# A change to a kernel

A Trainium2 kernel in Tile. Each change is traced through the code before it is run; then its result is given, and at the end why.

## The inputs

From the reference program:

~~~python
kernel_name = 'mk_macaron_d2_jaxref_r8_be6ae6'
~~~

The reference program's inputs, by name, type and shape:

~~~text
L0_attn_x: float32 [16, 512, 128]
L0_attn_WQ: float32 [128, 128]
L0_attn_WK: float32 [128, 128]
L0_attn_WV: float32 [128, 128]
L0_ffn_Wg: float32 [128, 8]
L0_ffn_bg: float32 [8]
L0_ffn_W1: float32 [8, 128, 512]
L0_ffn_b1: float32 [8, 512]
L0_ffn_W2: float32 [8, 512, 128]
L0_ffn_b2: float32 [8, 128]
L1_attn_W_in: float32 [512, 128]
L1_attn_conv_w1: float32 [256, 4]
L1_attn_conv_b1: float32 [256]
L1_attn_conv_w2: float32 [256, 4]
L1_attn_conv_b2: float32 [256]
L1_attn_conv_gates: float32 [2]
L1_attn_W_x: float32 [96, 256]
L1_attn_W_dt: float32 [256, 64]
L1_attn_b_dt: float32 [256]
L1_attn_A_log: float32 [256, 16]
L1_attn_D_param: float32 [256]
L1_attn_W_out: float32 [128, 256]
L1_ffn_gate_w: float32 [128, 8]
L1_ffn_w1: float32 [8, 128, 512]
L1_ffn_b1: float32 [8, 512]
L1_ffn_w2: float32 [8, 512, 128]
L1_ffn_b2: float32 [8, 128]
L1_ffn_gamma: float32 [128]
L1_ffn_beta: float32 [128]
~~~

## The kernel

This version passes the check below. Parts that the changes do not touch are left out, as marked.

~~~python
import itertools
import math
from contextlib import ExitStack
import concourse.bass as bass
import concourse.tile as tile
from concourse import mybir
from concourse._compat import with_exitstack
from concourse.masks import make_identity
F32 = mybir.dt.float32
I32 = mybir.dt.int32
AF = mybir.ActivationFunctionType
ALU = mybir.AluOpType
AX = mybir.AxisListType
PSUM = bass.MemoryType.PSUM
P = 128
NB, SEQ, D = 16, 512, 128
NT = SEQ // P
NTT = NB * NT
T = NB * SEQ
E, TOPK = 8, 2
# ... lines 21 to 23 left out
CAPP = -(-CAP // SEQ) * SEQ
NHI = E * CAPP // P
NOSLOT = E * CAPP
DI, NH = 256, 2
NS = 16
RANK = 64
NCH = 2
PAD = 6
EPS = 1e-5
HIDDEN = -1e30
LEAST = -1e29
NGR = 2
NBG = NB // NGR
NTG = NBG * NT
BS = 256
LBS = 8
NJ = BS // P
NBLK = NBG * SEQ * TOPK // BS + E - 1
END = object()
@with_exitstack
def macaron_kernel(ctx: ExitStack, tc: tile.TileContext, a: dict, out: bass.AP):
    nc = tc.nc
    const = ctx.enter_context(tc.tile_pool(name="const", bufs=1))
    xpool = ctx.enter_context(tc.tile_pool(name="x", bufs=1))
    small = ctx.enter_context(tc.tile_pool(name="small", bufs=4))
    xn_p = ctx.enter_context(tc.tile_pool(name="xn", bufs=2))
    ident = const.tile([P, P], F32, name="ident")
    make_identity(nc, ident)
    mhalf = const.tile([P, NT], F32, name="mhalf")
# ... lines 53 to 77 left out
    def normalize(src, dst):
        mean = small.tile([P, NT], F32, name="mean")
        nc.vector.tensor_reduce(mean, src, AX.X, ALU.add)
        nc.vector.tensor_scalar(mean, mean, 1.0 / D, None, ALU.mult)
        nc.vector.tensor_tensor(
            dst, src, mean.unsqueeze(2).to_broadcast([P, NT, D]), ALU.subtract
        )
        nc.vector.tensor_tensor(dst, dst, dst, ALU.mult)
        rs = small.tile([P, NT], F32, name="rs")
        nc.vector.tensor_reduce(rs, dst, AX.X, ALU.add)
        nc.vector.tensor_scalar(rs, rs, 1.0 / D, EPS, ALU.mult, ALU.add)
        nc.gpsimd.tensor_tensor(rs, rs, mhalf, ALU.pow)
        for j in range(NT):
            nc.vector.tensor_scalar(
                dst[:, j, :], src[:, j, :], mean[:, j : j + 1], rs[:, j : j + 1], ALU.subtract, ALU.mult
            )
    def transpose(src, psum):
        for j in range(NT):
            nc.tensor.transpose(psum[:, j * P : (j + 1) * P], src[:, j, :], ident)
    def bc(v, n):
        return v.unsqueeze(2).to_broadcast([P, n, E])
    def route(route_p, lg, n, keep=None, mix=True):
# ... lines 100 to 111 left out
        nc.vector.tensor_tensor(p, p, bc(rc, n), ALU.mult)
        revb = rev.unsqueeze(1).to_broadcast(full)
        tops, chosen = [], []
        for k in range(TOPK):
# ... lines 116 to 118 left out
            nc.vector.tensor_tensor(c, p, bc(m, n), ALU.is_equal)
# ... lines 120 to 122 left out
            nc.vector.tensor_tensor(c, c, bc(f, n), ALU.is_equal)
            if k + 1 < TOPK:
                nc.vector.scalar_tensor_tensor(p, c, -2.0, p, ALU.mult, ALU.add)
            tops.append(m)
            chosen.append(c)
# ... lines 128 to 136 left out
        cw = tile_("cw", full)
        for k in range(TOPK):
            nc.vector.tensor_tensor(chosen[k], chosen[k], bc(tops[k], n), ALU.mult)
        nc.vector.tensor_tensor(cw, chosen[0], chosen[1], ALU.add)
        return cw, tops
    def shared_bias(xb, cw, b2, ps_t, ps_y):
        ct = ps_t.tile([P, SEQ], F32, name="ps_t")
        for j in range(NT):
            nc.tensor.transpose(ct[:E, j * P : (j + 1) * P], cw[:, j, :], ident)
        cT = small.tile([E, SEQ], F32, name="cT", bufs=2)
        nc.vector.tensor_copy(cT, ct[:E, :])
        py = ps_y.tile([P, NT, D], F32, name="ps_y")
        for j in range(NT):
            nc.tensor.matmul(py[:, j, :], cT[:, j * P : (j + 1) * P], b2, start=True, stop=True)
        nc.vector.tensor_tensor(xb, xb, py, ALU.add)
    def expert(e, xT, w, act, h_p, ps_h, ps_y):
        hT = h_p.tile([P, NF, SEQ], F32, name="hT")
        for f in range(NF):
            ph = ps_h.tile([P, SEQ], F32, name="ps_h")
            nc.tensor.matmul(ph, w["w1"][:, e, f * P : (f + 1) * P], xT, start=True, stop=True)
            nc.scalar.activation(hT[:, f, :], ph, act, bias=w["b1"][:, e, f : f + 1])
        py = ps_y.tile([P, NT, D], F32, name="ps_y")
        for j in range(NT):
            for f in range(NF):
                nc.tensor.matmul(
                    py[:, j, :],
# ... lines 163 to 167 left out
        return py
    def l0_moe(w, bg, k0, lp, h_p, route_p, dram, ps_h, ps_y, ps_t, ps_g):
        normed = dram.tile([T, D], F32, name="normed")
        outs = dram.tile([NOSLOT + 1, D], F32, name="outs")
        nc.sync.dma_start(out=outs[NOSLOT : NOSLOT + 1, :], in_=k0["zero"])
        pl = ps_g.tile([P, NTT, E], F32, name="ps_g")
        def gather(dst, src, index):
            nc.gpsimd.indirect_dma_start(
                out=dst,
                out_offset=None,
                in_=src,
                in_offset=bass.IndirectOffsetOnAxis(ap=index, axis=0),
            )
        def front(b):
            xn = xn_p.tile([P, NT, D], F32, name="xn")
            normalize(x[b], xn)
            nc.sync.dma_start(
                out=normed[b * SEQ : (b + 1) * SEQ, :].rearrange("(j p) d -> p j d", p=P), in_=xn
            )
            pt = ps_t.tile([P, SEQ], F32, name="ps_t")
            transpose(xn, pt)
            xT = lp.tile([D, SEQ], F32, name="xT")
            nc.scalar.copy(xT, pt)
            for j in range(NT):
                nc.tensor.matmul(
                    pl[:, b * NT + j, :], xT[:, j * P : (j + 1) * P], w["wg"], start=True, stop=True
                )
        slot = route_p.tile([P, TOPK, NTT], F32, name="slot")
        whole = route_p.tile([P, TOPK, NTT], I32, name="whole")
        def middle():
            lg = route_p.tile([P, NTT, E], F32, name="lg")
            nc.vector.tensor_tensor(lg, pl, bg.unsqueeze(1).to_broadcast([P, NTT, E]), ALU.add)
            def keep(chosen):
                tot = route_p.tile([P, E, TOPK, NTT], F32, name="tot")
                run = route_p.tile([P, E, TOPK, NTT], F32, name="run")
                for k, c in enumerate(chosen):
                    pt = ps_h.tile([P, NTT, E], F32, name="ps_h")
                    nc.tensor.matmul(pt, k0["ones"], c, start=True, stop=True)
                    nc.vector.tensor_copy(tot[:, :, k, :], pt.rearrange("p t e -> p e t"))
                flat = lambda t: t.rearrange("p e k t -> p (e k t)")
                nc.vector.tensor_tensor_scan(
                    flat(run), flat(k0["restart"]), flat(tot), 0.0, ALU.mult, ALU.add
                )
                nc.vector.tensor_tensor(run, run, tot, ALU.subtract)
                for k, c in enumerate(chosen):
                    pt = ps_h.tile([P, NTT, E], F32, name="ps_h")
                    nc.tensor.matmul(pt, k0["upper"], c, start=True, stop=True)
                    pos = route_p.tile([P, NTT, E], F32, name="pos")
                    nc.vector.tensor_tensor(
                        pos, pt, run[:, :, k, :].rearrange("p e t -> p t e"), ALU.add
                    )
                    nc.vector.scalar_tensor_tensor(c, pos, float(CAP), c, ALU.is_lt, ALU.mult)
                    nc.vector.tensor_tensor(
                        pos, pos, k0["base"].unsqueeze(1).to_broadcast([P, NTT, E]), ALU.add
# ... lines 222 to 225 left out
            cw, weight = route(route_p, lg, NTT, keep)
# ... lines 227 to 229 left out
            lo = route_p.tile([P, TOPK, NTT], F32, name="lo")
# ... lines 231 to 233 left out
            nc.vector.tensor_copy(lo, part)
            pg = ps_g.tile([P, NHI], F32, name="ps_g")
            for k in range(TOPK):
                for i in range(NTT):
                    row = lp.tile([P, P], F32, name="row", bufs=4)
                    nc.vector.tensor_scalar(
                        row, k0["count"][:, :P], lo[:, k, i : i + 1], None, ALU.is_equal
                    )
                    col = lp.tile([P, NHI], F32, name="col", bufs=4)
# ... lines 243 to 251 left out
            for at in range(0, NHI, NT):
                pt = ps_t.tile([P, SEQ], F32, name="ps_t")
                for j in range(NT):
                    g = lp.tile([P, D], F32, name="g", bufs=12)
                    gather(g, normed, table[:, at + j : at + j + 1])
                    nc.tensor.transpose(pt[:, j * P : (j + 1) * P], g, ident)
                xT = lp.tile([D, SEQ], F32, name="xT")
                nc.vector.tensor_copy(xT, pt)
                py = expert(at * P // CAPP, xT, w, AF.Gelu_apprx_tanh, h_p, ps_h, ps_y)
                yo = lp.tile([P, NT, D], F32, name="yo")
                nc.vector.tensor_copy(yo, py)
                nc.sync.dma_start(
                    out=outs[at * P : at * P + SEQ, :].rearrange("(j p) d -> p j d", p=P), in_=yo
                )
            return cw, weight
        def back(b, cw, weight):
            shared_bias(x[b], cw[:, b * NT : (b + 1) * NT, :], w["b2"], ps_t, ps_y)
            for j in range(NT):
                i = b * NT + j
                for k in range(TOPK):
                    g = lp.tile([P, D], F32, name="g", bufs=12)
                    gather(g, outs, whole[:, k, i : i + 1])
                    nc.vector.scalar_tensor_tensor(
                        x[b][:, j, :], g, weight[k][:, i : i + 1], x[b][:, j, :], ALU.mult, ALU.add
                    )
        return front, middle, back
    def attention(b, wa, tril, at_p, ps_h, ps_y, ps_t):
        scale = D ** -0.5
        xn = xn_p.tile([P, NT, D], F32, name="xn")
        normalize(x[b], xn)
        pt = ps_t.tile([P, SEQ], F32, name="ps_t")
        transpose(xn, pt)
        xT = at_p.tile([D, SEQ], F32, name="a_xT", bufs=1)
        nc.scalar.copy(xT, pt)
        qk = []
        for n in ("wq", "wk"):
            pq = ps_h.tile([P, SEQ], F32, name="ps_h")
            nc.tensor.matmul(pq, wa[n], xT, start=True, stop=True)
            t = at_p.tile([P, SEQ], F32, name=f"a_{n}", bufs=1)
            nc.scalar.copy(t, pq)
            qk.append(t)
        q, k = qk
        pv = ps_h.tile([P, NT, D], F32, name="ps_h")
        for j in range(NT):
            nc.tensor.matmul(pv[:, j, :], xT[:, j * P : (j + 1) * P], wa["wv"], start=True, stop=True)
        v = at_p.tile([P, NT, D], F32, name="a_v")
        nc.scalar.copy(v, pv)
        for i in range(NT):
            n = (i + 1) * P
            s = ps_h.tile([P, SEQ], F32, name="ps_h")
# ... lines 302 to 306 left out
            g = small.tile([P, 1], F32, name="a_g")
            nc.vector.tensor_reduce(g, m[:, :n], AX.X, ALU.max)
            nc.vector.tensor_scalar(g, g, LEAST, -scale, ALU.max, ALU.mult)
            pr = at_p.tile([P, SEQ], F32, name="a_p")
            z = small.tile([P, 1], F32, name="a_z")
            nc.scalar.activation(pr[:, :n], m[:, :n], AF.Exp, bias=g, scale=scale, accum_out=z)
            nc.vector.reciprocal(z, z)
            pp = ps_t.tile([P, SEQ], F32, name="ps_t")
            for j in range(i + 1):
                nc.tensor.transpose(pp[:, j * P : (j + 1) * P], pr[:, j * P : (j + 1) * P], ident)
            pT = at_p.tile([P, SEQ], F32, name="a_pT")
            nc.scalar.copy(pT[:, :n], pp[:, :n])
            po = ps_y.tile([P, D], F32, name="ps_y")
            for j in range(i + 1):
                nc.tensor.matmul(
                    po, pT[:, j * P : (j + 1) * P], v[:, j, :], start=j == 0, stop=j == i
                )
            nc.vector.scalar_tensor_tensor(x[b][:, i, :], po, z, x[b][:, i, :], ALU.mult, ALU.add)
    with ExitStack() as l0:
        wpool = l0.enter_context(tc.tile_pool(name="w_l0", bufs=1))
        dram = l0.enter_context(tc.tile_pool(name="dram", bufs=2, space=bass.MemoryType.DRAM))
        lp = l0.enter_context(tc.tile_pool(name="l0", bufs=2))
        route_p = l0.enter_context(tc.tile_pool(name="route", bufs=1))
        h_p = l0.enter_context(tc.tile_pool(name="h", bufs=2))
        at_p = l0.enter_context(tc.tile_pool(name="attn", bufs=2))
        ps_h = l0.enter_context(tc.tile_pool(name="ps_h", bufs=3, space=PSUM))
        ps_y = l0.enter_context(tc.tile_pool(name="ps_y", bufs=2, space=PSUM))
        ps_t = l0.enter_context(tc.tile_pool(name="ps_t", bufs=2, space=PSUM))
        ps_g = l0.enter_context(tc.tile_pool(name="ps_g", bufs=1, space=PSUM))
        w0 = load_experts(wpool, "l0", "L0_ffn_Wg", "L0_ffn_W1", "L0_ffn_b1", "L0_ffn_W2", "L0_ffn_b2")
        bg = load(wpool, "l0_bg", a["L0_ffn_bg"].partition_broadcast(P), [P, E])
        wa = {n: load(wpool, f"a_w{n}", a[f"L0_attn_W{n.upper()}"], [D, D]) for n in "qkv"}
        wa = {f"w{n}": t for n, t in wa.items()}
        ones = wpool.tile([P, P], F32, name="ones")
        nc.gpsimd.memset(ones, 1.0)
        tril = wpool.tile([P, P], F32, name="tril")
# ... lines 343 to 346 left out
        upper = wpool.tile([P, P], F32, name="upper")
# ... lines 348 to 351 left out
        restart = wpool.tile([P, E, TOPK, NTT], F32, name="restart")
        nc.gpsimd.memset(restart, 1.0)
        nc.gpsimd.memset(restart[:, :, 0, 0:1], 0.0)
        zero = wpool.tile([1, D], F32, name="zero")
        nc.gpsimd.memset(zero, 0.0)
        def whole_numbers(name, n, base, step, by_row):
            t = wpool.tile([P, n], I32, name=f"{name}_i")
            nc.gpsimd.iota(t, pattern=[[step, n]], base=base, channel_multiplier=by_row)
            f = wpool.tile([P, n], F32, name=name)
# ... lines 361 to 371 left out
        moe = lambda: l0_moe(w0, bg, k0, lp, h_p, route_p, dram, ps_h, ps_y, ps_t, ps_g)
        front, middle, before = moe()
        for b in range(NB):
            front(b)
        routed = middle()
        front, middle, after = moe()
        for step in range(NB + 2):
            if step < NB:
                before(step, *routed)
            if 0 <= step - 1 < NB:
                attention(step - 1, wa, tril, at_p, ps_h, ps_y, ps_t)
            if 0 <= step - 2:
                front(step - 2)
        routed = middle()
        for b in range(NB):
            after(b, *routed)
    with ExitStack() as l1:
        wpool = l1.enter_context(tc.tile_pool(name="w_mamba", bufs=1))
        dram = l1.enter_context(tc.tile_pool(name="dram1", bufs=2, space=bass.MemoryType.DRAM))
        xT_p = l1.enter_context(tc.tile_pool(name="xT1", bufs=2))
        xg_p = l1.enter_context(tc.tile_pool(name="xg", bufs=NBG))
        lg_p = l1.enter_context(tc.tile_pool(name="lg1", bufs=2))
        route_p = l1.enter_context(tc.tile_pool(name="route1", bufs=1))
# ... lines 395 to 403 stand in the diff
        gamma = load(wpool, "gamma", a["L1_ffn_gamma"], [D, 1])
        beta = load(wpool, "beta", a["L1_ffn_beta"], [D, 1])
        win = load(wpool, "win", a["L1_attn_W_in"], [D, 2 * DI])
        cw = [load(wpool, f"cw{i}", a[f"L1_attn_conv_w{i}"], [P, NH, 4]) for i in (1, 2)]
        cb = [load(wpool, f"cb{i}", a[f"L1_attn_conv_b{i}"], [P, NH]) for i in (1, 2)]
        wx = load(wpool, "wx", a["L1_attn_W_x"], [P, NH, RANK + 2 * NS])
        wdt = load(wpool, "wdt", a["L1_attn_W_dt"], [RANK, DI])
        bdt = load(wpool, "bdt", a["L1_attn_b_dt"], [P, NH])
        dp = load(wpool, "dp", a["L1_attn_D_param"], [P, NH])
        wout = load(wpool, "wout", a["L1_attn_W_out"], [P, NH, D])
        am = load(wpool, "am", a["L1_attn_A_log"], [P, NH, NS])
        nc.scalar.activation(am, am, AF.Exp)
        nc.vector.tensor_scalar(am, am, -1.0, None, ALU.mult)
        gates = load(wpool, "gates", a["L1_attn_conv_gates"].partition_broadcast(P), [P, 2])
        gm = small.tile([P, 1], F32, name="gm")
        nc.vector.tensor_reduce(gm, gates, AX.X, ALU.max)
        nc.vector.tensor_scalar(gates, gates, gm, None, ALU.subtract)
        nc.scalar.activation(gates, gates, AF.Exp)
# ... lines 422 to 431 stand in the diff
        nc.gpsimd.affine_select(
            out=upper1, in_=ones1, compare_op=ALU.is_gt, fill=0.0, base=0, pattern=[[1, P]],
            channel_multiplier=-1,
        )
        restart1 = wpool.tile([P, E, TOPK, NTG], F32, name="restart1")
        nc.gpsimd.memset(restart1, 1.0)
        nc.gpsimd.memset(restart1[:, :, 0, 0:1], 0.0)
        blk_i = wpool.tile([P, NBLK], I32, name="blk_i")
        nc.gpsimd.iota(blk_i, pattern=[[1, NBLK]], base=0, channel_multiplier=0)
        blk = wpool.tile([P, NBLK], F32, name="blk")
        nc.vector.tensor_copy(blk, blk_i)
        empty = wpool.tile([P, NJ, D], F32, name="empty")
        nc.gpsimd.memset(empty, 0.0)
        slots = []
        for g in range(NGR):
            t = dram.tile([NBLK * BS, D], F32, name=f"slots_{g}", bufs=1)
            for j in range(NBLK):
                nc.sync.dma_start(
                    out=t[j * BS : (j + 1) * BS, :].rearrange("(j p) d -> p j d", p=P), in_=empty
                )
            slots.append(t)
        def l1_moe(g, n_call):
            lg = lg_p.tile([P, NTG, E], F32, name="lg1")
            results = dram.tile([NBLK * BS, D], F32, name=f"results_{g}", bufs=2)
            st = {}
            def front(b):
                xb, at = x[b], (b - g * NBG) * NT
                stat = small.tile([P, NT, 6], F32, name="stat")
                mv = small.tile([P, NT, 2], F32, name="mv")
                for j in range(NT):
                    nc.vector.bn_stats(stat[:, j, :], xb[:, j, :])
                for j in range(NT):
                    nc.vector.bn_aggr(mv[:, j, :], stat[:, j, :])
                mean, var = mv[:, :, 0], mv[:, :, 1]
                q = small.tile([P, 2, NT], F32, name="q")
                nc.vector.tensor_scalar(q[:, 0, :], var, EPS, None, ALU.add)
                nc.vector.tensor_scalar(q[:, 1, :], var, 1.0 + EPS, EPS * EPS, ALU.mult, ALU.add)
                nc.gpsimd.tensor_tensor(q, q, mhalf2, ALU.pow)
                off = small.tile([P, 2, NT], F32, name="off")
                nc.vector.scalar_tensor_tensor(
                    off, mean.unsqueeze(1).to_broadcast([P, 2, NT]), -1.0, q, ALU.mult, ALU.mult
                )
                xn = xg_p.tile([P, NT, D], F32, name="xg")
                for j in range(NT):
                    nc.scalar.activation(
                        xn[:, j, :], xb[:, j, :], AF.Identity,
                        bias=off[:, 1, j : j + 1], scale=q[:, 1, j : j + 1],
                    )
                nc.vector.tensor_scalar(q[:, 0, :], q[:, 0, :], 0.5, 1.0, ALU.mult, ALU.add)
                nc.vector.tensor_scalar(off[:, 0, :], off[:, 0, :], 0.5, None, ALU.mult)
                for j in range(NT):
                    nc.vector.tensor_scalar(
                        xb[:, j, :], xb[:, j, :], q[:, 0, j : j + 1], off[:, 0, j : j + 1],
                        ALU.mult, ALU.add,
                    )
                pt = ps_t.tile([P, SEQ], F32, name="ps_t")
                transpose(xn, pt)
                xT = xT_p.tile([D, SEQ], F32, name="f_xT")
                nc.vector.tensor_scalar(xT, pt, gamma, beta, ALU.mult, ALU.add)
                pg = ps_t.tile([P, NT, E], F32, name="ps_t")
                for j in range(NT):
                    nc.tensor.matmul(
                        pg[:, j, :], xT[:, j * P : (j + 1) * P], wg, start=True, stop=True
                    )
                nc.vector.tensor_copy(lg[:, at : at + NT, :], pg)
                st[b] = xn
            def routes():
                whole = lg_p.tile([P, TOPK, NTG], I32, name="whole1")
                expert_of = lg_p.tile([P, NBLK], I32, name="expert_of")
                def places(chosen):
                    tot = route_p.tile([P, E, TOPK, NTG], F32, name="tot1")
                    run = route_p.tile([P, E, TOPK, NTG], F32, name="run1")
                    for k, c in enumerate(chosen):
                        pt = ps_h.tile([P, NTG, E], F32, name="ps_h")
                        nc.tensor.matmul(pt, ones1, c, start=True, stop=True)
                        nc.vector.tensor_copy(tot[:, :, k, :], pt.rearrange("p t e -> p e t"))
                    flat = lambda t: t.rearrange("p e k t -> p (e k t)")
                    nc.vector.tensor_tensor_scan(
                        flat(run), flat(restart1), flat(tot), 0.0, ALU.mult, ALU.add
                    )
                    n = route_p.tile([P, E], F32, name="n1")
                    nc.vector.tensor_scalar(
                        n, run[:, :, TOPK - 1, NTG - 1], float(BS - 1), None, ALU.add
# ... lines 515 to 523 left out
                    first = route_p.tile([P, E], F32, name="first")
                    nc.vector.tensor_tensor(first, upto, n, ALU.subtract)
                    nc.vector.tensor_scalar(first, first, float(BS), None, ALU.mult)
                    past = route_p.tile([P, NBLK, E], F32, name="past")
                    nc.vector.tensor_tensor(
                        past, upto.unsqueeze(1).to_broadcast([P, NBLK, E]),
                        blk.unsqueeze(2).to_broadcast([P, NBLK, E]), ALU.is_le,
# ... lines 531 to 534 left out
                    nc.vector.tensor_tensor(run, run, tot, ALU.subtract)
                    rf = run.rearrange("p e k t -> p e (k t)")
                    nc.vector.tensor_tensor(
                        rf, rf, first.unsqueeze(2).to_broadcast([P, E, TOPK * NTG]), ALU.add
                    )
                    slot = route_p.tile([P, TOPK, NTG], F32, name="slot1")
                    for k, c in enumerate(chosen):
                        pt = ps_h.tile([P, NTG, E], F32, name="ps_h")
                        nc.tensor.matmul(pt, upper1, c, start=True, stop=True)
                        pos = route_p.tile([P, NTG, E], F32, name="pos1")
                        nc.vector.tensor_tensor(
                            pos, pt, run[:, :, k, :].rearrange("p e t -> p t e"), ALU.add
# ... lines 547 to 550 left out
                _, weight = route(lg_p, lg, NTG, places, mix=False)
                key = f"scatter_{n_call}"
                for b in range(g * NBG, (g + 1) * NBG):
                    for j in range(NT):
                        i = (b - g * NBG) * NT + j
                        for k in range(TOPK):
                            ins = nc.gpsimd.indirect_dma_start(
                                out=slots[g],
                                out_offset=bass.IndirectOffsetOnAxis(ap=whole[:, k, i : i + 1], axis=0),
                                in_=st[b][:, j, :],
# ... lines 561 to 566 left out
                st["whole"], st["weight"], st["expert_of"] = whole, weight, expert_of
            def blocks():
                w1d, w2d = a["L1_ffn_w1"], a["L1_ffn_w2"]
                b1d, b2d = a["L1_ffn_b1"], a["L1_ffn_b2"]
                for i in range(NBLK):
                    e = nc.sync.value_load(
                        st["expert_of"][0:1, i : i + 1], min_val=0, max_val=E - 1
# ... lines 574 to 582 left out
                    nc.sync.dma_start(out=b2b, in_=b2d[one, :].to_broadcast([P, D]))
                    rows = slice(i * BS, (i + 1) * BS)
                    xs = bl_p.tile([P, NJ, D], F32, name="xs", bufs=3)
                    nc.sync.dma_start(
                        out=xs, in_=slots[g][rows, :].rearrange("(j p) d -> p j d", p=P)
                    )
                    pt = ps_t.tile([P, BS], F32, name="ps_t")
                    for j in range(NJ):
                        nc.tensor.transpose(pt[:, j * P : (j + 1) * P], xs[:, j, :], ident)
                    xT = bl_p.tile([D, BS], F32, name="bl_xT")
                    nc.vector.tensor_scalar(xT, pt, gamma, beta, ALU.mult, ALU.add)
                    hT = bl_p.tile([P, NF, BS], F32, name="hT1")
                    for f in range(0, NF, 2):
                        ph = ps_h.tile([P, 2, BS], F32, name="ps_h")
                        for o in range(2):
                            nc.tensor.matmul(
                                ph[:, o, :], w1b[:, (f + o) * P : (f + o + 1) * P], xT,
                                start=True, stop=True,
                            )
                            nc.scalar.activation(
                                hT[:, f + o, :], ph[:, o, :], AF.Gelu, bias=b1b[:, f + o : f + o + 1]
                            )
                    py = ps_y.tile([P, NJ, D], F32, name="ps_y")
                    for j in range(NJ):
                        for f in range(NF):
                            nc.tensor.matmul(
                                py[:, j, :], hT[:, f, j * P : (j + 1) * P], w2b[:, f, :],
                                start=f == 0, stop=f == NF - 1,
                            )
                    yo = bl_p.tile([P, NJ, D], F32, name="yo1", bufs=3)
                    nc.vector.tensor_tensor(
                        yo, py, b2b.unsqueeze(1).to_broadcast([P, NJ, D]), ALU.add
                    )
                    nc.sync.dma_start(
                        out=results[rows, :].rearrange("(j p) d -> p j d", p=P), in_=yo
                    )
                    yield
            def back(b):
                for j in range(NT):
                    i = (b - g * NBG) * NT + j
                    for k in range(TOPK):
                        gt = bl_p.tile([P, D], F32, name="gt", bufs=12)
                        nc.gpsimd.indirect_dma_start(
                            out=gt,
                            out_offset=None,
                            in_=results,
                            in_offset=bass.IndirectOffsetOnAxis(
                                ap=st["whole"][:, k, i : i + 1], axis=0
                            ),
                        )
                        nc.vector.scalar_tensor_tensor(
                            x[b][:, j, :], gt, st["weight"][k][:, i : i + 1], x[b][:, j, :],
                            ALU.mult, ALU.add,
# ... lines 636 to 797 stand in the diff
    import numpy as np
    from concourse.bass_utils import run_bass_kernel_spmd
    def turned(w):
        return w.T
    def halves(w):
        return np.moveaxis(w.reshape(NH, P, *w.shape[1:]), 0, 1)
    layout = {
        "L0_attn_WQ": turned,
        "L0_attn_WK": turned,
        "L0_attn_WV": turned,
        "L0_ffn_bg": lambda w: w.reshape(1, E),
        "L1_attn_W_in": turned,
        "L1_attn_conv_gates": lambda w: w.reshape(1, 2),
        "L1_attn_W_x": lambda w: halves(w.T),
        "L1_attn_W_dt": turned,
        "L1_attn_W_out": lambda w: halves(w.T),
        "L1_ffn_gamma": lambda w: w.reshape(D, 1),
        "L1_ffn_beta": lambda w: w.reshape(D, 1),
    }
    for n in ("conv_w1", "conv_w2", "conv_b1", "conv_b2", "b_dt", "A_log", "D_param"):
        layout[f"L1_attn_{n}"] = halves
# ... lines 819 to 828 left out
    out = nc.dram_tensor("out_0", (NB, SEQ, D), F32, kind="ExternalOutput").ap()
# ... lines 830 to 833 left out
~~~

## The check

Each version is built for the chip and then run in the instruction-level simulator with its race detector on. The run must end, and the outputs must be finite and agree with the reference within bounds. A version can fail by a data race, a semaphore race, a deadlock, NaN or inf, wrong values, a read of memory that it has not written, or a refusal by the build. The simulator fills memory that was never written with NaN and refuses most reads of bytes that still belong to an earlier tile. Tile gives a tile its slot at its first write; tiles of one tag take their slots in the order in which the code first writes them, while other ready work may be reordered; a deadlock over slots is found when the kernel is built.

## Change 1, to the kernel above

~~~diff
--- before.py
+++ after.py
@@ -395,9 +395,11 @@
         we_p = l1.enter_context(tc.tile_pool(name="we", bufs=3))
         bl_p = l1.enter_context(tc.tile_pool(name="bl", bufs=2))
         m_p = l1.enter_context(tc.tile_pool(name="mamba", bufs=1))
-        s_p = l1.enter_context(tc.tile_pool(name="scan", bufs=2))
-        ps_h = l1.enter_context(tc.tile_pool(name="ps_h1", bufs=3, space=PSUM))
-        ps_y = l1.enter_context(tc.tile_pool(name="ps_y1", bufs=2, space=PSUM))
+        bc_p = l1.enter_context(tc.tile_pool(name="bc", bufs=3))
+        s_p = l1.enter_context(tc.tile_pool(name="scan", bufs=4))
+        ps_h = l1.enter_context(tc.tile_pool(name="ps_h1", bufs=2, space=PSUM))
+        ps_y = l1.enter_context(tc.tile_pool(name="ps_y1", bufs=1, space=PSUM))
+        ps_a = l1.enter_context(tc.tile_pool(name="ps_a", bufs=2, space=PSUM))
         ps_t = l1.enter_context(tc.tile_pool(name="ps_t1", bufs=1, space=PSUM))
         ps_s = l1.enter_context(tc.tile_pool(name="ps_s", bufs=1, space=PSUM))
         wg = load(wpool, "l1_wg", a["L1_ffn_gate_w"], [D, E])
@@ -422,10 +424,6 @@
         nc.vector.tensor_reduce(gm, gates, AX.X, ALU.add)
         nc.vector.reciprocal(gm, gm)
         nc.vector.tensor_scalar(gates, gates, gm, None, ALU.mult)
-        pick = wpool.tile([2 * NS, 2 * NS, P], F32, name="pick")
-        nc.vector.tensor_copy(
-            pick, ident[: 2 * NS, : 2 * NS].unsqueeze(2).to_broadcast([2 * NS, 2 * NS, P])
-        )
         ones1 = wpool.tile([P, P], F32, name="ones1")
         nc.gpsimd.memset(ones1, 1.0)
         upper1 = wpool.tile([P, P], F32, name="upper1")
@@ -636,162 +634,198 @@
                         )
             return front, routes, blocks, back
         def mamba(b):
-            xn = xn_p.tile([P, NT, D], F32, name="xn")
-            normalize(x[b], xn)
-            pt = ps_t.tile([P, SEQ], F32, name="ps_t")
-            transpose(xn, pt)
-            xT = xT_p.tile([D, SEQ], F32, name="m_xT")
-            nc.scalar.copy(xT, pt)
-            xp = m_p.tile([P, NH, PAD + SEQ], F32, name="xp", tag="xp")
-            nc.gpsimd.memset(xp[:, :, :PAD], 0.0)
-            zs = m_p.tile([P, NH, SEQ], F32, name="zs")
-            for c in range(2 * NH):
-                ph = ps_h.tile([P, SEQ], F32, name="ps_h")
-                nc.tensor.matmul(ph, win[:, c * P : (c + 1) * P], xT, start=True, stop=True)
-                if c < NH:
-                    nc.scalar.copy(xp[:, c, PAD:], ph)
-                else:
-                    nc.scalar.activation(zs[:, c - NH, :], ph, AF.Silu)
-            yield
-            xc = m_p.tile([P, NH, SEQ], F32, name="xc")
-            for h in range(NH):
-                for i, dil in enumerate((1, 2)):
-                    t = m_p.tile([P, SEQ], F32, name=f"cv{i}")
-                    for k in range(4):
-                        at = PAD - dil * (3 - k)
-                        src = xp[:, h, at : at + SEQ]
-                        if k == 0:
-                            nc.vector.tensor_scalar(t, src, cw[i][:, h, 0:1], None, ALU.mult)
+            st = {}
+            def before():
+                stat = small.tile([P, NT, 6], F32, name="stat")
+                mv = small.tile([P, NT, 2], F32, name="mv")
+                for j in range(NT):
+                    nc.vector.bn_stats(stat[:, j, :], x[b][:, j, :])
+                for j in range(NT):
+                    nc.vector.bn_aggr(mv[:, j, :], stat[:, j, :])
+                rs = small.tile([P, NT], F32, name="rs")
+                nc.vector.tensor_scalar(rs, mv[:, :, 1], EPS, None, ALU.add)
+                nc.gpsimd.tensor_tensor(rs, rs, mhalf, ALU.pow)
+                off = small.tile([P, NT], F32, name="m_off")
+                nc.vector.scalar_tensor_tensor(off, mv[:, :, 0], -1.0, rs, ALU.mult, ALU.mult)
+                xn = xn_p.tile([P, NT, D], F32, name="xn")
+                for j in range(NT):
+                    nc.scalar.activation(
+                        xn[:, j, :], x[b][:, j, :], AF.Identity,
+                        bias=off[:, j : j + 1], scale=rs[:, j : j + 1],
+                    )
+                pt = ps_t.tile([P, SEQ], F32, name="ps_t")
+                transpose(xn, pt)
+                xT = xT_p.tile([D, SEQ], F32, name="m_xT")
+                nc.scalar.copy(xT, pt)
+                yield
+                xp = m_p.tile([P, NH, PAD + SEQ], F32, name="xp")
+                nc.gpsimd.memset(xp[:, :, :PAD], 0.0)
+                zs = m_p.tile([P, NH, SEQ], F32, name="zs", bufs=2)
+                for c in range(2 * NH):
+                    ph = ps_h.tile([P, SEQ], F32, name="ps_h")
+                    nc.tensor.matmul(ph, win[:, c * P : (c + 1) * P], xT, start=True, stop=True)
+                    if c < NH:
+                        nc.scalar.copy(xp[:, c, PAD:], ph)
+                    else:
+                        nc.scalar.activation(zs[:, c - NH, :], ph, AF.Silu)
+                    yield
+                xc = m_p.tile([P, NH, SEQ], F32, name="xc", bufs=2)
+                for h in range(NH):
+                    for i, dil in enumerate((1, 2)):
+                        t = m_p.tile([P, SEQ], F32, name=f"cv{i}")
+                        for k in range(4):
+                            at = PAD - dil * (3 - k)
+                            src = xp[:, h, at : at + SEQ]
+                            if k == 0:
+                                nc.vector.tensor_scalar(t, src, cw[i][:, h, 0:1], None, ALU.mult)
+                            else:
+                                nc.vector.scalar_tensor_tensor(
+                                    t, src, cw[i][:, h, k : k + 1], t, ALU.mult, ALU.add
+                                )
+                        nc.scalar.activation(t, t, AF.Silu, bias=cb[i][:, h : h + 1])
+                        if i == 0:
+                            nc.vector.tensor_scalar(xc[:, h, :], t, gates[:, 0:1], None, ALU.mult)
                         else:
                             nc.vector.scalar_tensor_tensor(
-                                t, src, cw[i][:, h, k : k + 1], t, ALU.mult, ALU.add
+                                xc[:, h, :], t, gates[:, 1:2], xc[:, h, :], ALU.mult, ALU.add
                             )
-                    nc.scalar.activation(t, t, AF.Silu, bias=cb[i][:, h : h + 1])
-                    if i == 0:
-                        nc.vector.tensor_scalar(xc[:, h, :], t, gates[:, 0:1], None, ALU.mult)
-                    else:
-                        nc.vector.scalar_tensor_tensor(
-                            xc[:, h, :], t, gates[:, 1:2], xc[:, h, :], ALU.mult, ALU.add
-                        )
-                yield
-            low = m_p.tile([RANK, SEQ], F32, name="low")
-            bcs = m_p.tile([2 * NS, SEQ], F32, name="bcs")
-            for dst, lo, n in ((low, 0, RANK), (bcs, RANK, 2 * NS)):
+                        yield
+                both = m_p.tile([RANK + 2 * NS, SEQ], F32, name="both")
                 ph = ps_h.tile([P, SEQ], F32, name="ps_h")
                 for h in range(NH):
                     nc.tensor.matmul(
-                        ph[:n, :], wx[:, h, lo : lo + n], xc[:, h, :], start=h == 0, stop=h == NH - 1
-                    )
-                nc.scalar.copy(dst, ph[:n, :])
-            dl = m_p.tile([P, NH, SEQ], F32, name="dl", tag="xp")
-            ex = m_p.tile([P, NH, SEQ], F32, name="ex")
-            tmp = m_p.tile([P, NH, SEQ], F32, name="tmp")
-            for h in range(NH):
-                ph = ps_h.tile([P, SEQ], F32, name="ps_h")
-                nc.tensor.matmul(ph, wdt[:, h * P : (h + 1) * P], low, start=True, stop=True)
-                nc.scalar.activation(dl[:, h, :], ph, AF.Relu, bias=bdt[:, h : h + 1])
-                nc.scalar.activation(ex[:, h, :], ph, AF.Abs, bias=bdt[:, h : h + 1])
-            nc.scalar.activation(ex, ex, AF.Exp, scale=-1.0)
-            nc.vector.tensor_scalar(tmp, ex, 1.0, 1.0, ALU.add, ALU.subtract)
-            nc.vector.tensor_tensor(tmp, ex, tmp, ALU.subtract)
-            nc.vector.tensor_tensor(dl, dl, tmp, ALU.add)
-            nc.scalar.activation(ex, ex, AF.Ln, bias=1.0)
-            nc.vector.tensor_tensor(dl, dl, ex, ALU.add)
-            dx = ex
-            nc.vector.tensor_tensor(dx, dl, xc, ALU.mult)
-            yield
-            py = [ps_s.tile([P, SEQ], F32, name=f"ps_s{h}") for h in range(NH)]
-            for g in range(NS // NCH):
-                wide = []
-                for first in (0, NS):
-                    t = s_p.tile([P, NCH, SEQ], F32, name=f"wide{first}")
-                    for i in range(NCH):
-                        ph = ps_h.tile([P, SEQ], F32, name="ps_h")
+                        ph[: RANK + 2 * NS, :], wx[:, h, :], xc[:, h, :], start=h == 0, stop=h == NH - 1
+                    )
+                nc.scalar.copy(both, ph[: RANK + 2 * NS, :])
+                rows = dram.tile([2, NS, SEQ], F32, name="rows", bufs=3)
+                nc.sync.dma_start(out=rows.rearrange("c n s -> (c n) s"), in_=both[RANK:, :])
+                dl = m_p.tile([P, NH, SEQ], F32, name="dl", bufs=2)
+                ex = m_p.tile([P, NH, SEQ], F32, name="ex")
+                tmp = m_p.tile([P, NH, SEQ], F32, name="tmp")
+                for h in range(NH):
+                    ph = ps_h.tile([P, SEQ], F32, name="ps_h")
+                    nc.tensor.matmul(
+                        ph, wdt[:, h * P : (h + 1) * P], both[:RANK, :], start=True, stop=True
+                    )
+                    nc.scalar.activation(dl[:, h, :], ph, AF.Relu, bias=bdt[:, h : h + 1])
+                    nc.scalar.activation(ex[:, h, :], ph, AF.Abs, bias=bdt[:, h : h + 1])
+                yield
+                nc.scalar.activation(ex, ex, AF.Exp, scale=-1.0)
+                nc.vector.tensor_scalar(tmp, ex, 1.0, 1.0, ALU.add, ALU.subtract)
+                nc.vector.tensor_tensor(tmp, ex, tmp, ALU.subtract)
+                yield
+                nc.vector.tensor_tensor(dl, dl, tmp, ALU.add)
+                nc.scalar.activation(ex, ex, AF.Ln, bias=1.0)
+                nc.vector.tensor_tensor(dl, dl, ex, ALU.add)
+                yield
+                dx = m_p.tile([P, NH, SEQ], F32, name="dx", bufs=2)
+                nc.vector.tensor_tensor(dx, dl, xc, ALU.mult)
+                st.update(zs=zs, xc=xc, dl=dl, dx=dx, rows=rows)
+                yield
+            def states():
+                zs, xc, dl, dx, rows = (st[n] for n in ("zs", "xc", "dl", "dx", "rows"))
+                py = [ps_s.tile([P, SEQ], F32, name=f"ps_s{h}") for h in range(NH)]
+                for g in range(NS // NCH):
+                    bc = bc_p.tile([P, 2, NCH, SEQ], F32, name="bc")
+                    nc.sync.dma_start(
+                        out=bc,
+                        in_=rows[:, g * NCH : (g + 1) * NCH, :]
+                        .unsqueeze(0)
+                        .to_broadcast([P, 2, NCH, SEQ]),
+                    )
+                    for h in range(NH):
+                        u = s_p.tile([P, NCH, SEQ], F32, name="u")
+                        nc.vector.tensor_tensor(
+                            u, bc[:, 0], dx[:, h, :].unsqueeze(1).to_broadcast([P, NCH, SEQ]), ALU.mult
+                        )
+                        for i in range(NCH):
+                            n = g * NCH + i
+                            da = ps_a.tile([P, SEQ], F32, name="ps_a")
+                            nc.scalar.activation(
+                                da, dl[:, h, :], AF.Exp, scale=am[:, h, n : n + 1]
+                            )
+                            nc.vector.tensor_tensor_scan(
+                                u[:, i, :], da, u[:, i, :], 0.0, ALU.mult, ALU.add
+                            )
+                        nc.gpsimd.tensor_tensor(u, u, bc[:, 1], ALU.mult)
+                        for i in range(NCH):
+                            nc.tensor.matmul(
+                                py[h],
+                                ident,
+                                u[:, i, :],
+                                start=g == 0 and i == 0,
+                                stop=g == NS // NCH - 1 and i == NCH - 1,
+                            )
+                        yield
+                ys = m_p.tile([P, NH, SEQ], F32, name="ys")
+                for h in range(NH):
+                    nc.vector.scalar_tensor_tensor(
+                        ys[:, h, :], xc[:, h, :], dp[:, h : h + 1], py[h], ALU.mult, ALU.add
+                    )
+                nc.vector.tensor_tensor(ys, ys, zs, ALU.mult)
+                po = ps_y.tile([P, NT, D], F32, name="ps_y")
+                for j in range(NT):
+                    for h in range(NH):
                         nc.tensor.matmul(
-                            ph, pick[:, first + g * NCH + i, :], bcs, start=True, stop=True
+                            po[:, j, :],
+                            ys[:, h, j * P : (j + 1) * P],
+                            wout[:, h, :],
+                            start=h == 0,
+                            stop=h == NH - 1,
                         )
-                        nc.scalar.copy(t[:, i, :], ph)
-                    wide.append(t)
-                for h in range(NH):
-                    da = s_p.tile([P, NCH, SEQ], F32, name="da")
-                    nc.gpsimd.memset(da[:, :, 0:1], 0.0)
-                    for i in range(NCH):
-                        n = g * NCH + i
-                        nc.scalar.activation(
-                            da[:, i, 1:], dl[:, h, 1:], AF.Exp, scale=am[:, h, n : n + 1]
-                        )
-                    u = s_p.tile([P, NCH, SEQ], F32, name="u")
-                    nc.vector.tensor_tensor(
-                        u, wide[0], dx[:, h, :].unsqueeze(1).to_broadcast([P, NCH, SEQ]), ALU.mult
-                    )
-                    flat = lambda t: t.rearrange("p n s -> p (n s)")
-                    nc.vector.tensor_tensor_scan(flat(u), flat(da), flat(u), 0.0, ALU.mult, ALU.add)
-                    nc.gpsimd.tensor_tensor(u, u, wide[1], ALU.mult)
-                    for i in range(NCH):
-                        nc.tensor.matmul(
-                            py[h],
-                            ident,
-                            u[:, i, :],
-                            start=g == 0 and i == 0,
-                            stop=g == NS // NCH - 1 and i == NCH - 1,
-                        )
-                    yield
-            for h in range(NH):
-                nc.vector.scalar_tensor_tensor(
-                    tmp[:, h, :], xc[:, h, :], dp[:, h : h + 1], py[h], ALU.mult, ALU.add
-                )
-            nc.vector.tensor_tensor(tmp, tmp, zs, ALU.mult)
-            po = ps_y.tile([P, NT, D], F32, name="ps_y")
-            for j in range(NT):
-                for h in range(NH):
-                    nc.tensor.matmul(
-                        po[:, j, :],
-                        tmp[:, h, j * P : (j + 1) * P],
-                        wout[:, h, :],
-                        start=h == 0,
-                        stop=h == NH - 1,
-                    )
-            nc.vector.tensor_tensor(x[b], x[b], po, ALU.add)
-            yield
+                nc.vector.tensor_tensor(x[b], x[b], po, ALU.add)
+                yield
+            return before, states
         def members(g):
             return range(g * NBG, (g + 1) * NBG)
-        def turn(main, filler, every):
-            for n, _ in enumerate(main):
-                if n % every == every - 1:
-                    next(filler, END)
         ma = [l1_moe(g, g) for g in range(NGR)]
+        mb = [l1_moe(g, NGR + g) for g in range(NGR)]
         for g in range(NGR):
             front, routes, _, _ = ma[g]
             for b in members(g):
                 front(b)
             routes()
-        todo = iter(())
-        for g in range(NGR):
-            _, _, blocks, back = ma[g]
-            mb = l1_moe(g, NGR + g)
-            if g == 0:
-                for _ in blocks():
+        for _ in ma[0][2]():
+            pass
+        parts = [mamba(b) for b in range(NB)]
+        def finish(g):
+            for b in members(g):
+                mb[g][3](b)
+                nc.sync.dma_start(out=out[b].rearrange("(j p) d -> p j d", p=P), in_=x[b])
+                yield
+        def ahead(b):
+            if 0 < b:
+                mb[(b - 1) // NBG][0](b - 1)
+                yield
+            if b + 1 < NB:
+                ma[(b + 1) // NBG][3](b + 1)
+                yield
+                yield from parts[b + 1][0]()
+        ma[0][3](0)
+        for _ in parts[0][0]():
+            pass
+        experts = ma[1][2]()
+        for b in range(NB):
+            if b == NBG + 1:
+                mb[0][1]()
+                experts = itertools.chain(mb[0][2](), finish(0))
+            side = ahead(b)
+            for n, _ in enumerate(parts[b][1]()):
+                next(side, END)
+                if n % 3 == 2:
+                    next(experts, END)
+            for _ in side:
+                pass
+            if b == NBG - 1:
+                for _ in experts:
                     pass
-                todo = ma[1][2]()
-            def steps(back=back, front=mb[0], g=g):
-                for b in members(g):
-                    back(b)
-                    yield
-                    yield from mamba(b)
-                    front(b)
-                    yield
-            turn(steps(), todo, 4)
-            for _ in todo:
-                pass
-            mb[1]()
-            def finish(mb=mb, g=g):
-                yield from mb[2]()
-                for b in members(g):
-                    mb[3](b)
-                    nc.sync.dma_start(out=out[b].rearrange("(j p) d -> p j d", p=P), in_=x[b])
-                    yield
-            todo = finish()
-        for _ in todo:
+        for _ in experts:
+            pass
+        mb[1][0](NB - 1)
+        mb[1][1]()
+        for _ in mb[1][2]():
+            pass
+        for _ in finish(1):
             pass
 def kernel(**inputs):
     import concourse.bacc as bacc
~~~

### Trace

**Step 1. The diff, hunk by hunk.**
- Pools: `bc_p` (3 bufs) and `ps_a` (2 banks) are new; `s_p` goes 2→4, `ps_h1` 3→2, `ps_y1` 2→1.
- `pick` goes, 2·16·128·4 = 16384 bytes a partition.
- `mamba` becomes `before` and `states`. It drops `wide0`, `wide16`, `da`, `low`, `bcs` and the tag shared by `xp` and `dl`. It adds `both`, `dx`, `ys`, `bc`, a DRAM tile `rows`, and `bufs=2` on `zs`, `xc`, `dl`, `dx`.
- The driver: `mb` is made up front; `ahead`, `finish` and `experts` replace `steps` and `turn`.

**Step 2. PSUM.** Banks: ps_h1 2, ps_y1 1, ps_a 2, ps_t1 1, `ps_s0` and `ps_s1` one each. That is 8 of 8. Each tile is at most [P, 512] fp32, 2 KiB, one bank. It fits.

**Step 3. Does the scan still restart for each state?** Before, `da[:, :, 0:1]` was zeroed so one flat scan over two states restarted. Now each `i` has its own scan with initial 0.0, so the first result is da·0 + u[0] = u[0]. `da` is written over all 512 columns before that read. VectorE has one PSUM input (`da`) and one SBUF input (`u`), which is legal. The later GpSimd multiply takes `u` and `bc[:, 1]`, both SBUF.

**Step 4. The joined projection and rows.** `ph[:96]` takes `wx[:, h, :]`, 96 columns; `both[:64]` feeds `wdt`, which also has 64 partitions from 0. `both[64:]` has 32 rows, stored as c·16 + n. Thus `rows[0]` holds the former `first = 0` rows and `rows[1]` the former `first = NS` rows. The broadcast load for g=0 takes n=0,1, for g=3 n=6,7, for g=7 n=14,15. Tile orders the DRAM write before the read as a tracked dependency. Nothing is lost with `pick`.

**Step 5. Norm.** `bn_stats`/`bn_aggr` give mean and variance; `off = -mean·rs` and Identity with that bias and scale gives (x−mean)·rs. `mhalf` is [P, NT], the same shape as `rs`. Shapes agree.

**Step 6. Slots across stages.** `before(b+1)` runs beside `states(b)`, so `zs`, `xc`, `dl`, `dx` each need two slots and have them. `before(b+2)` begins in the next trip, after the code of `states(b)`. `xp`, `ex`, `tmp`, `both` live only inside `before`. For `xg`, eight slots: `mb[0]` fronts 0..7 run in trips 1..8, `mb[0][1]()` scatters at the start of trip 9, and front 8 follows. No slot cycle appears there.

**Step 7. Are the results written before `back` reads them?** `states` yields 16+1 = 17 times, so `n % 3 == 2` holds at n=2,5,8,11,14: five expert blocks per trip. Before trip 7, 35 of NBLK = 8·512·2/256 + 7 = 39 blocks are in the code. In trip 7 `ahead(7)` first issues front(6), then at n=1 `ma[1][3](8)`, still at 35 blocks. The remaining four blocks come later, at n=2 and on. So `back(8)` can gather from rows 35·256 = 8960 upward before they are written. This hits only if batch 8 has rows there. Rows are ordered by expert, then k, then t; batch 8 is the first of its group, so its rows lie at the start and near the middle of expert 7's range, usually below block 35. It is a data-dependent fault, not certain.

**Step 8. SBUF growth.** `m_p` before: xp/dl 4144, zs, xc, ex, tmp 4·4096, cv0, cv1, low, bcs 4·2048 = 28720. After: xp 4144, zs, xc, dl, dx 4·8192, cv0, cv1, both 3·2048, ex, tmp, ys 3·4096 = 55344. `s_p`: 32768 → 16384. `bc`: 3·8192 = 24576. `pick`: −16384. Net: 26624 − 16384 + 24576 − 16384 = +18432 bytes. That is large enough to need the total.

**Step 9. The sum for the second stage, bytes per partition.**
- x 16·2048 = 32768; xn 4096; xg 16384; xT1 (two names, two slots) 8192; mamba 55344; scan 16384; bc 24576. Sum 157744.
- bl without `hT1`: xs 3072, bl_xT 2048, yo1 3072, gt 6144. Sum 172080.
- Weights: win 2048, wx 768, wdt 1024, wout 1024, am 128, ones1 512, upper1 512, restart1 2048, blk and blk_i 312, empty 1024. Sum 181480.
- route1: tot1 and run1 4096, past 1248, pos1 1024, slot1 256. Sum 188104.
- lg1, two slots: lg1 1024, `p` 1024, two live `chosen` 2048, whole1 256, expert_of 156. Sum 197120.
- small's `cT` 4096 (that pool spans both stages), ident 512, about 1.4 KB of small statistics. Sum near 203100.
- `hT1` costs 2048·NF. The streamed `w1b`, `w2b`, `b2b`, with `we` at 3 bufs, cost about 3072·NF + 1536.

NF's value and the allocation lines of `w1b`, `w2b` are left out. `for f in range(0, NF, 2)` with `f + o` makes NF even, so at least 2.

**Step 10. Against the limit.** The Trainium skill's SBUF page gives 224 KiB active less 16 KiB descriptor scratch, about 208 KiB = 212992 bytes. NF=2 gives near 214900, over by about 1.9 KB. NF=4 gives near 225100, over by about 12 KB. Less 18432, the earlier version stands near 196500 or 206700: both fit, and NF=6 would not have. So both widths consistent with the passing kernel overflow. The NF=2 margin is thin and rests on hidden tiles; NF=4 is the more natural reading of a loop that steps by two.

**Step 11. Weighing.** Space is decided at build, ahead of the possible early gather of step 7, and does not depend on data. The forecast is that the build will find no room for the second stage's pools. The doubt is in the unseen width and allocations; if it fits, the early `back(8)` is the remaining risk.

Verdict before the run: the build refuses it (chance of passing: 30 in 100).

### Result

The version was refused by the build.

~~~text
ValueError: Not enough space for pool "scan" with 16 kb per partition, max_allocated=0 in MemoryType.SB. There was 1.28125 kb per partition left
  Pool allocated at kernel.py:399
  line 865, in kernel: macaron_kernel(tc, aps, out)
~~~

## Trying a fix

Step 10 foresaw the overflow. Pool "scan" asks for 16 KiB, its four 4096-byte `u` slots, with 1.28125 KiB left, so 15072 bytes are missing. The repair must free that much; dead mamba tiles supply most. The early `back(8)` of step 7 is mended too.

~~~diff
--- before.py
+++ after.py
@@ -397,5 +397,5 @@
         m_p = l1.enter_context(tc.tile_pool(name="mamba", bufs=1))
         bc_p = l1.enter_context(tc.tile_pool(name="bc", bufs=3))
-        s_p = l1.enter_context(tc.tile_pool(name="scan", bufs=4))
+        s_p = l1.enter_context(tc.tile_pool(name="scan", bufs=3))
         ps_h = l1.enter_context(tc.tile_pool(name="ps_h1", bufs=2, space=PSUM))
         ps_y = l1.enter_context(tc.tile_pool(name="ps_y1", bufs=1, space=PSUM))
@@ -659,5 +659,5 @@
                 nc.scalar.copy(xT, pt)
                 yield
-                xp = m_p.tile([P, NH, PAD + SEQ], F32, name="xp")
+                xp = m_p.tile([P, NH, PAD + SEQ], F32, name="xp", tag="xp")
                 nc.gpsimd.memset(xp[:, :, :PAD], 0.0)
                 zs = m_p.tile([P, NH, SEQ], F32, name="zs", bufs=2)
@@ -701,6 +701,6 @@
                 nc.sync.dma_start(out=rows.rearrange("c n s -> (c n) s"), in_=both[RANK:, :])
                 dl = m_p.tile([P, NH, SEQ], F32, name="dl", bufs=2)
-                ex = m_p.tile([P, NH, SEQ], F32, name="ex")
-                tmp = m_p.tile([P, NH, SEQ], F32, name="tmp")
+                ex = m_p.tile([P, NH, SEQ], F32, name="ex", bufs=2)
+                tmp = m_p.tile([P, NH, SEQ], F32, name="tmp", tag="xp")
                 for h in range(NH):
                     ph = ps_h.tile([P, SEQ], F32, name="ps_h")
@@ -719,5 +719,5 @@
                 nc.vector.tensor_tensor(dl, dl, ex, ALU.add)
                 yield
-                dx = m_p.tile([P, NH, SEQ], F32, name="dx", bufs=2)
+                dx = ex
                 nc.vector.tensor_tensor(dx, dl, xc, ALU.mult)
                 st.update(zs=zs, xc=xc, dl=dl, dx=dx, rows=rows)
@@ -758,5 +758,5 @@
                             )
                         yield
-                ys = m_p.tile([P, NH, SEQ], F32, name="ys")
+                ys = xc
                 for h in range(NH):
                     nc.vector.scalar_tensor_tensor(
@@ -810,4 +810,7 @@
                 mb[0][1]()
                 experts = itertools.chain(mb[0][2](), finish(0))
+            if b == NBG - 1:
+                for _ in experts:
+                    pass
             side = ahead(b)
             for n, _ in enumerate(parts[b][1]()):
@@ -817,7 +820,4 @@
             for _ in side:
                 pass
-            if b == NBG - 1:
-                for _ in experts:
-                    pass
         for _ in experts:
             pass
~~~

Reusing `ex` as `dx`, `xc` as `ys`, and the `xp` slot for `tmp` frees 12288 bytes; a third instead of a fourth `u` slot cuts the request by 4096. Together 16384 covers 15072, leaving about 1.28 KiB. `xp` is dead before `tmp`, and `xc` is last read by the operation that overwrites it. The remaining blocks now precede `back(8)`. What remains is a fault that the build refusal hid, such as a race around `rows`. Chance of passing: 77 in 100.

The patched version passed the check.

The pass bears out the sum: 16384 bytes freed against 15072 missing, so the patch cures the refusal; it was not run on a chip. It gives up the fourth `u` slot, though `scan` stays deeper than the old two, and `tmp` now waits for `xp`. The moved drain of `experts` closes step 7's order, but places the remaining blocks ahead of trip 7 instead of beside it. No run tested that hunk alone or showed its fault.

## Why change 1 failed

The rule, that all pools open together must fit a partition, comes from the message. The net growth of at least 18432 bytes less the shortfall shows that the passing kernel had a little over 3.3 KB free; that margin, with one slot for each tag of the mamba pool, let it fit. The pool `scan`, the last SBUF pool opened, is named because only 1.28125 KiB is left for its 16 KiB; it shrank itself.

On a chip. The build refuses this version, so no program exists and nothing reaches a chip.

The trace in hindsight. The forecast was right. Steps 8 to 10 decided it: growth of 18432 bytes, then a total above the limit. Step 8 gives the net growth slightly too low: it leaves out `m_off`, a new name in the pool `small` with its four slots, too few bytes to change the verdict. Steps 9 and 10 rested on left-out lines, the value of `NF` and the streamed weight tiles. The printed shortfall is about 3 KB above the estimate for `NF` = 4 and far from the 1.9 KB for 2, so 4 is likely; the rest is likely unseen tiles. Step 7's possible second fault, `back(8)` issued with 35 of 39 blocks in the code, was not run. The patched version does not have it: `if b == NBG - 1:` now drains `experts` before `side = ahead(b)`.

To carry over. When a change adds slots or tiles to pools that are open together, add up the bytes per partition of the whole stage, taking off what the change removes. The pool that the refusal names may be only the last one opened.
